# A change to a kernel

A Trainium2 kernel in Tile. Each change is traced through the code before it is run; then its result is given, and at the end why.

## The inputs

From the reference program:

~~~python
kernel_name = 'mk_adaln_d2_jaxref_r4_f5a8ec'
~~~

The reference program's inputs, by name, type and shape:

~~~text
L0_attn_x: float32 [1, 2048, 512]
L0_attn_Wq: float32 [512, 512]
L0_attn_bq: float32 [512]
L0_attn_Wk: float32 [512, 64]
L0_attn_bk: float32 [64]
L0_attn_Wv: float32 [512, 64]
L0_attn_bv: float32 [64]
L0_attn_Wo: float32 [512, 512]
L0_attn_bo: float32 [512]
L0_ffn_gate_weight: float32 [64, 512]
L0_ffn_gate_up_proj: float32 [64, 384, 512]
L0_ffn_down_proj: float32 [64, 512, 192]
L0_ffn_similarity: float32 [64, 64]
L0_c: float32 [1, 512]
L0_wmod: float32 [512, 3072]
L1_attn_Wq: float32 [512, 512]
L1_attn_bq: float32 [512]
L1_attn_Wkv: float32 [512, 256]
L1_attn_bkv: float32 [256]
L1_attn_Wo: float32 [512, 512]
L1_attn_bo: float32 [512]
L1_ffn_SU_ug: float32 [512]
L1_ffn_SU_dp: float32 [2048]
L1_ffn_Wscale_ug: float32 [4096]
L1_ffn_Wscale_dp: float32 [512]
L1_ffn_W_up: float32 [2048, 512]
L1_ffn_W_gate: float32 [2048, 512]
L1_ffn_W_down: float32 [512, 2048]
L1_c: float32 [1, 512]
L1_wmod: float32 [512, 3072]
~~~

## The kernel

This version passes the check below. Parts that the changes do not touch are left out, as marked.

~~~python
import math
from contextlib import ExitStack, nullcontext
import numpy as np
import concourse.bacc as bacc
import concourse.bass as bass
import concourse.tile as tile
from concourse import mybir
from concourse._compat import with_exitstack
from concourse.bass_utils import run_bass_kernel_spmd
F32 = mybir.dt.float32
F16 = mybir.dt.float16
I32 = mybir.dt.int32
# ... lines 13 to 16 left out
PSUM = bass.MemoryType.PSUM
DRAM = bass.MemoryType.DRAM
P = 128
T = 2048
NT = T // P
D = 512
KC = D // P
HD = 32
# ... lines 25 to 27 left out
NWIN = 32
TQ = 32 * (NWIN - 1) + 64
TQT = -(-TQ // P)
E = 64
TOPK = 8
FI = 192
FB = FI - P
ROOM = (
    440, 384, 352, 344, 332, 320, 312, 312, 304, 296, 292, 288, 284, 280, 276, 268,
    260, 256, 252, 252, 248, 248, 240, 240, 232, 228, 220, 220, 212, 204, 200, 184,
)
_TILES = [-(-n // P) for n in ROOM]
FIRST = [2 * sum(_TILES[: r // 2]) + (r % 2) * _TILES[r // 2] for r in range(E)]
# ... lines 41 to 48 stand in the diff
def _hadamard(n):
    h = np.ones((1, 1), np.float32)
    while h.shape[0] < n:
        h = np.block([[h, h], [h, -h]])
    return h.astype(np.float32)
def _constants():
    p = np.arange(P)
    parts = {}
    parts["ident"] = np.eye(P)
    parts["had"] = _hadamard(P)
    rot = np.zeros((P, P))
    ev = np.arange(0, P, 2)
    rot[ev + 1, ev] = -1.0
    rot[ev, ev + 1] = 1.0
    parts["rot"] = rot
    parts["ltri"] = p[:, None] < p[None, :]
# ... lines 65 to 67 left out
    parts["mask0"] = np.where(p[None, :] <= p[:, None], 0.0, NEG)
    parts["mask1"] = np.concatenate([np.where(win & ((k >= 16) | (p[:, None] >= 64)), 0.0, NEG), meta], axis=1)
    parts["mask2"] = np.concatenate([np.where(win, 0.0, NEG), meta], axis=1)
    parts["iota"] = np.tile(np.arange(NJ), (P, 1))
    parts["tok"] = np.arange(NT)[None, :] * P + p[:, None]
    parts["tok1"] = parts["tok"] + 1
    parts["none"] = T + p[:, None] + 1
    e, r = p % E, np.arange(E)
    parts["own"] = e[:, None]
    parts["away"] = r[None, :] - e[:, None]
    parts["id2"] = r[None, :] == e[:, None]
    parts["upto"] = (p[:, None] < E) & (p[:, None] < e[None, :])
    parts["expert"] = np.tile(e[:, None], (1, P))
    parts["last"] = (E - 1 - e)[:, None]
    parts["lastrow"] = np.tile(E - 1 - r, (P, 1))
    parts["room"] = np.tile(np.repeat(ROOM, 2), (P, 1))
    parts["base"] = np.tile(np.array(FIRST) * P, (P, 1))
    at = 0
    for name, a in parts.items():
        _COLS[name] = (at, at + a.shape[1])
        at += a.shape[1]
    return np.ascontiguousarray(np.concatenate([a.astype(np.float32) for a in parts.values()], axis=1))
def _rope_tables():
    inv = (1.0 / np.float32(10000.0) ** (np.arange(0, HD, 2, dtype=np.float32) / np.float32(HD))).astype(np.float32)
    ang = np.arange(T, dtype=np.float32)[:, None] * inv[None, :]
    rows = (np.arange(P) % HD) // 2
    return np.ascontiguousarray(np.stack([np.cos(ang).T[rows], np.sin(ang).T[rows]]).astype(np.float32))
_CONST = _constants()
_ROPE = _rope_tables()
@with_exitstack
def block_kernel(ctx: ExitStack, tc: tile.TileContext, t: dict, out: bass.AP):
# ... lines 99 to 105 stand in the diff
        shape[axis] = n
        return a.to_broadcast(shape)
    const = ctx.enter_context(tc.tile_pool(name="const", bufs=1))
    xpool = ctx.enter_context(tc.tile_pool(name="xres", bufs=1))
    dram = ctx.enter_context(tc.tile_pool(name="scratch", bufs=1, space=DRAM))
    small = ctx.enter_context(tc.tile_pool(name="small", bufs=4))
    cst = const.tile([P, _CONST.shape[1]], F32, tag="cst", name="cst")
    nc.sync.dma_start(out=cst, in_=t["const"])
    def con(name):
        a, b = _COLS[name]
        return cst[:, a:b]
    ident, had, rot = con("ident"), con("had"), con("rot")
    iota = con("iota")
    x_sb = xpool.tile([P, NT, D], F32, tag="x", name="x_sb")
    for i in range(NT):
        (nc.sync if i % 2 else nc.scalar).dma_start(out=x_sb[:, i, :], in_=t["x"][i * P : (i + 1) * P, :])
# ... lines 122 to 125 left out
    h_d = dram.tile([T + P, D + E], F32, tag="h_d", name="h_d")
    wd_d = dram.tile([P, FC, D], F32, tag="wd_d", name="wd_d")
    sums = [dram.tile([T + P, D], F32, tag=f"sum{k}", name=f"sum{k}") for k in range(NSUM)]
    def load(pool, key, shape, eng=None):
        a = pool.tile(shape, F32, tag=key, name=key)
        (eng or nc.sync).dma_start(out=a, in_=t[key])
        return a
# ... lines 133 to 140 left out
    def modulate(layer, want, pool, wpool, psum, ptag="ps"):
# ... lines 142 to 145 left out
        for n, kind in want.items():
# ... lines 147 to 149 left out
            if kind == "col":
# ... lines 151 to 171 left out
    def normed(tiles, pool, tag):
        n = len(tiles)
        mv = small.tile([P, n, 2], F32, tag="mv", name=f"mv_{tag}_{tiles[0]}")
        for a, i in enumerate(tiles):
            st = small.tile([P, 6], F32, tag="st", name=f"st_{tag}_{i}")
            V.bn_stats(st, x_sb[:, i, :])
# ... lines 178 to 182 left out
        for a, i in enumerate(tiles):
            xn = pool.tile([P, D], F32, tag="xn", name=f"xn_{tag}_{i}")
            V.tensor_scalar(xn, x_sb[:, i, :], mv[:, a, 0:1], rs[:, a : a + 1], ALU.subtract, ALU.mult)
            got.append(xn)
        return got
    def normed_T(tiles, hT, c0, scale, shift, pool, psum, tag, ptag="ps", keep=None):
        xs = normed(tiles, pool, tag)
        if keep is not None:
            for i, xn in zip(tiles, xs):
                nc.sync.dma_start(out=keep[i * P : (i + 1) * P, 0:D], in_=xn)
        n = len(tiles) * P
        for c in range(KC):
            ps = psum.tile([P, D], F32, tag=ptag, name=f"nT_{tag}_{tiles[0]}_{c}")
            for a, xn in enumerate(xs):
                TE.transpose(ps[:, a * P : (a + 1) * P], xn[:, c * P : (c + 1) * P], ident)
            if c % 2:
                S.activation(hT[:, c, c0 : c0 + n], ps[:, :n], AF.Identity, bias=shift[:, c : c + 1], scale=scale[:, c : c + 1])
            else:
                V.tensor_scalar(hT[:, c, c0 : c0 + n], ps[:, :n], scale[:, c : c + 1], shift[:, c : c + 1], ALU.mult, ALU.add)
    modp = ctx.enter_context(tc.tile_pool(name="modp", bufs=1))
    want = {0: "col", 1: "col", 2: "gate", 3: "col", 4: "col", 5: "gate"}
# ... lines 204 to 221 stand in the diff
        wk = load(ap, "L0_Wk", [P, KC, P])
        wv = load(ap, "L0_Wv", [P, KC, 64])
        wo = load(ap, "L0_Wo", [P, KC, D], nc.scalar)
        bq = load(ap, "L0_bq", [P, KC])
        bk = load(ap, "L0_bk", [P, 1])
        bv = load_row(ap, "L0_bv", 64)
        bo = load_row(ap, "L0_bo", D)
        qT = kp.tile([P, KC, TQ], F32, tag="qT", name="qT")
        kbd = kp.tile([P, 4, TQ], F32, tag="kbd", name="kbd")
        vbd = kp.tile([P, NWIN, 66], F32, tag="vbd", name="vbd")
        G.memset(kbd, 0.0)
        G.memset(vbd, 0.0)
        V.memset(vbd[0:64, :, 32], 1.0)
        V.memset(vbd[64:128, :, 65], 1.0)
        with tc.tile_pool(name="a0h", bufs=1) as hp, tc.tile_pool(name="a0w", bufs=1) as wp, tc.tile_pool(
            name="a0n", bufs=5
        ) as np_, tc.tile_pool(name="a0ps", bufs=6, space=PSUM) as psA:
            m0 = modulate(0, want, modp, wp, psA)
            widen(m0[2], wp, "02")
            widen(m0[5], wp, "05")
            for k in range(KC):
                V.tensor_tensor(wo[:, k, :], wo[:, k, :], m0[2], ALU.mult)
            V.tensor_tensor(bo, bo, m0[2], ALU.mult)
            hT = hp.tile([P, KC, TQT * P], F32, tag="hT", name="hT0")
            for g in range(0, TQT, 4):
                normed_T(list(range(g, min(g + 4, TQT))), hT, g * P, m0[1], m0[0], np_, psA, "a0")
            third = TQ // 3
            for n in range(3):
                cols = slice(n * third, (n + 1) * third)
                ps = psA.tile([P, D], F32, tag="ps", name=f"k0_{n}")
                for k in range(KC):
                    mm(ps[:, :third], wk[:, k, :], hT[:, k, cols], k == 0, k == KC - 1)
                for b in range(4):
                    r = slice(32 * b, 32 * b + 32)
                    V.tensor_scalar(kbd[r, b, cols], ps[r, :third], bk[r, :], None, ALU.add)
                for c in range(KC):
                    ps = psA.tile([P, D], F32, tag="ps", name=f"q0_{n}_{c}")
# ... lines 259 to 261 left out
            for n8 in range(0, NWIN, 8):
                ps = psA.tile([P, 8, HD], F32, tag="ps", name=f"v0_{n8}")
                for a in range(8):
                    q0 = 32 * (n8 + a)
                    for g in range(2):
                        r = slice(64 * g, 64 * g + 64)
                        for k in range(KC):
                            mm(ps[r, a, :], hT[:, k, q0 : q0 + 64], wv[:, k, 32 * g : 32 * g + 32], k == 0, k == KC - 1)
                for g in range(2):
                    r = slice(64 * g, 64 * g + 64)
                    V.tensor_tensor(
                        vbd[r, n8 : n8 + 8, 33 * g : 33 * g + 32],
                        ps[r, :, :],
# ... lines 275 to 280 stand in the diff
            name="p_m", bufs=2, space=PSUM
        ) as p_m:
            probs, heads = {}, {}
            def soft0(m, hf):
                s = p_s.tile([P, 8, 64], F32, tag="s", name=f"s0_{m}_{hf}")
                for c2 in range(2):
                    for w in range(2):
                        q0 = 32 * (2 * m + w)
                        mm(
                            s[64 * w : 64 * w + 64, 4 * c2 : 4 * c2 + 4, :],
                            qT[:, 2 * hf + c2, q0 : q0 + 64],
                            kbd[:, :, q0 : q0 + 64],
# ... lines 293 to 299 left out
            def value0(m, hf):
                pr = probs.pop((m, hf))
                pt = p_t.tile([P, 4, P], F32, tag="t", name=f"pt0_{m}_{hf}")
                for j in range(4):
                    TE.transpose(pt[:, j, :], pr[:, 2 * j : 2 * j + 2, :], ident)
# ... lines 305 to 317 left out
                    heads[m] = sp.tile([P, 16, HD], F32, tag="os", name=f"os0_{m}")
                V.tensor_tensor(heads[m][:, 8 * hf : 8 * hf + 8, :], o[:, :, 0:32], bc(rc, 2, HD), ALU.mult)
            def project(i, o_sb, w_sb, sp, p_m, tag):
                oT = p_m.tile([P, KC, P], F32, tag="m", name=f"oT_{tag}_{i}")
                flat = o_sb.rearrange("p h d -> p (h d)")
                for c in range(KC):
                    TE.transpose(oT[:, c, :], flat[:, c * P : (c + 1) * P], ident)
                oTs = sp.tile([P, KC, P], F32, tag="oTs", name=f"oTs_{tag}_{i}")
                S.copy(oTs, oT)
                po = p_m.tile([P, D], F32, tag="m", name=f"po_{tag}_{i}")
                for c in range(KC):
                    mm(po, oTs[:, c, :], w_sb[:, c, :], c == 0, c == KC - 1)
# ... lines 330 to 337 stand in the diff
                nc.sync.dma_start(
                    out=sums[k].rearrange("(p r) d -> p r d", p=P), in_=bc(zero, 1, (T + P) // P)
                )
            for b in range(2):
                nc.sync.dma_start(out=sim[E * b : E * b + E, :], in_=t["L0_sim"])
            off = rn.tile([P, E], F32, tag="off", name="off", bufs=1)
            V.tensor_scalar(off, con("id2"), -1.0, 1.0, ALU.mult, ALU.add)
            V.tensor_tensor(sim, sim, off, ALU.mult)
            V.tensor_tensor(sim, sim, con("id2"), ALU.add)
            V.memset(ones16, 1.0)
            V.tensor_copy(ident16, ident)
            V.tensor_copy(ltri16, con("ltri"))
            V.tensor_copy(iota8, bc(iota, 2, TOPK))
            later = {}
            def route(m, a):
                g = m - 3
                def logits():
                    hT = rn.tile([P, KC, D], F32, tag="hT", name=f"hTr_{g}", bufs=1)
                    normed_T(list(range(g, g + 4)), hT, 0, m0[4], m0[3], rn, p_m, "f0", "m", h_d)
                    lg = p_m.tile([P, 4, E], F32, tag="m", name=f"lg_{g}")
                    for b in range(4):
                        for c in range(KC):
                            mm(lg[:, b, :], hT[:, c, b * P : (b + 1) * P], gw[:, c, :], c == 0, c == KC - 1)
                    mx = small.tile([P, 4], F32, tag="lmx", name=f"lmx_{g}")
                    V.tensor_reduce(mx, lg, X, ALU.max)
                    V.tensor_tensor(pb[:, g : g + 4, :], lg, bc(mx, 2, E), ALU.subtract)
                def choose():
                    p4 = pb[:, g : g + 4, :]
# ... lines 366 to 370 left out
                    t4 = rn.tile([P, 4, TOPK], F32, tag="t4", name=f"t4_{g}", bufs=2)
                    V.memset(t4, -1.0)
                    left = rn.tile([P, 2, 4, E], F32, tag="left", name=f"left_{g}", bufs=1)
                    for b in range(4):
                        i = g + b
                        V.max(top[:, i, :], pb[:, i, :])
                        V.tensor_copy(t4[:, b, 0:4], top[:, i, 0:4])
                        V.match_replace(left[:, 0, b, :], t4[:, b, :], pb[:, i, :], -1.0)
                        V.match_replace(left[:, 1, b, :], top[:, i, :], pb[:, i, :], -1.0)
                    for c in range(2):
                        V.tensor_scalar(sel[:, g : g + 4, c, :], left[:, c], 0.0, None, ALU.is_lt)
                    st = p_m.tile([P, D], F32, tag="m", name=f"st_{g}")
                    for b in range(4):
                        mm(st[0:E, b * P : (b + 1) * P], sel[:, g + b, 1, :], ident16)
                    S.copy(selT[:, g * P : (g + 4) * P], st[0:E, :])
# ... lines 386 to 389 left out
                    V.tensor_tensor(p4, p4, sel[:, g : g + 4, 1, :], ALU.mult)
                    V.tensor_tensor(p4, p4, bc(t4s, 2, E), ALU.mult)
                    st = p_m.tile([P, 2, P], F32, tag="m", name=f"spT_{g}")
                    for b in range(2):
                        i = g + 2 * b
                        TE.transpose(st[:, b, :], pb[:, i : i + 2, :].rearrange("p i e -> p (i e)"), ident)
                    S.copy(pT[:, g // 2 : g // 2 + 2, :], st)
                later.setdefault(a + 1, []).append(logits)
                later.setdefault(a + 2, []).append(choose)
            units = [(m, hf) for m in range(NT) for hf in range(2)]
            for a in range(len(units) + 4):
                if a < len(units):
                    soft0(*units[a])
                if 0 < a <= len(units):
                    m, hf = units[a - 1]
                    value0(m, hf)
                    if hf == 1:
                        project(m, heads.pop(m), wo, sp, p_m, "a0")
                        if m % 4 == 3:
                            route(m, a)
                for step in later.pop(a, ()):
                    step()
    su_dp = load(l1, "L1_su_dp", [P, FC])
    ws_dp = load_row(l1, "L1_ws_dp", D)
    bo1 = load_row(l1, "L1_bo", D)
    order = rp.tile([1, E], I32, tag="order", name="order")
    gidx2 = rp.tile([P, MORE], I32, tag="gidx2", name="gidx2")
    tidx = rp.tile([P, ST], I32, tag="tidx", name="tidx")
    more = rp.tile([P, 1], I32, tag="more", name="more")
    s8 = rp.tile([P, NT, TOPK], F32, tag="s8", name="s8")
    tlf = rp.tile([P, NT, TOPK], F16, tag="tlf", name="tlf")
    paf = rp.tile([P, NT, TOPK], F16, tag="paf", name="paf")
    rank_more = rp.tile([P, MORE], F32, tag="rank_more", name="rank_more")
    served = ExitStack()
    ew = served.enter_context(tc.tile_pool(name="ew", bufs=4))
    st_ = {}
    def gather(dst, src, idx):
        return G.indirect_dma_start(
            out=dst, out_offset=None, in_=src[:, :], in_offset=bass.IndirectOffsetOnAxis(ap=idx, axis=0)
        )
    def fetch_w(r):
        after = tc.issue_after(st_["fetched"].ins) if "fetched" in st_ else nullcontext()
        with after:
            row = nc.values_load(order[0:1, r : r + 1], engines=(nc.sync.engine,), min_val=0, max_val=(E - 1) * P)
            w1 = ew.tile([P, KC, 2 * FI], F32, tag="w1", name=f"w1_{r}")
            nc.sync.dma_start(out=w1.rearrange("p k f -> p (k f)"), in_=t["L0_gu"][bass.ds(row, P), :])
            w2 = ew.tile([P, 2, D], F32, tag="w2", name=f"w2_{r}")
            nc.sync.dma_start(out=w2[:, 0, :], in_=t["L0_dn"][bass.ds(row, P), 0:D])
            h = slice(64 * (r % 2), 64 * (r % 2) + 64)
            st_["fetched"] = nc.sync.dma_start(out=w2[h, 1, :], in_=t["L0_dn"][bass.ds(row, FB), D:])
        st_[r] = {"w": (w1, w2)}
    with tc.tile_pool(name="rw", bufs=1) as rw, tc.tile_pool(name="rh", bufs=3) as rh:
        with tc.tile_pool(name="p_q", bufs=3, space=PSUM) as p_q, tc.tile_pool(
            name="p_b", bufs=1, space=PSUM
        ) as p_b:
            id2, own = con("id2"), con("own")
            cnt = p_q.tile([P, 2, E], F32, tag="q", name="cnt")
            for i in range(NT):
                mm(cnt, ones16, sel[:, i], i == 0, i == NT - 1)
# ... lines 449 to 453 left out
            V.tensor_tensor(cand, sim, first, ALU.mult)
# ... lines 455 to 470 left out
            map16 = rw.tile([P, E], F16, tag="map16", name="map16")
            V.tensor_copy(map16, map2)
            selm = rw.tile([P, NT, E], F16, tag="selm", name="selm")
            acc = rw.tile([P, NT + 1, E], F16, tag="acc", name="acc")
            V.memset(acc[:, 0, :], 0.0)
            pf = p_b.tile([P, 2, D], F32, tag="pf", name="pf")
            for h in range(2):
                ms = p_q.tile([P, 8, E], F32, tag="q", name=f"ms_{h}")
                for i in range(8):
                    c0 = (8 * h + i) * P
                    mm(ms[:, i, :], selT[:, c0 : c0 + P], map16[0:E, :])
# ... lines 482 to 484 left out
            for i in range(NT):
                r = slice(E * (i // 8), E * (i // 8) + E)
                o = pf[r, (i % 8) // 4, (i % 4) * P : (i % 4 + 1) * P]
                mm(o, selm[:, i, :], ltri16, True, False)
                mm(o, acc[:, i, :], ones16, False, True)
            mT = p_b.tile([P, 2, D], F32, tag="mT", name="mT")
            for h in range(2):
                for b in range(2):
                    c0 = (2 * h + b) * D
                    mm(mT[E * h : E * h + E, b, :], map16[0:E, :], selT[:, c0 : c0 + D])
# ... lines 495 to 499 left out
            V.tensor_scalar(kcol, nq[:, E : E + 1], float(E), con("last"), ALU.mult, ALU.add)
# ... lines 501 to 513 left out
            TE.transpose(mps, map2, ident)
# ... lines 515 to 522 left out
            for a in range(NT // 2):
                for b in range(2):
                    r = slice(E * b, E * b + E)
                    mm(pws[b][:, a, :], pT[r, a, :], mapr[r, :])
            for b in range(2):
                S.copy(pw[:, b:NT:2, :], pws[b])
            nc.sync.dma_start(out=h_d[0:T, D:].rearrange("(i p) e -> p i e", p=P), in_=pw)
# ... lines 530 to 553 left out
            t8 = rw.tile([P, NT, TOPK], I32, tag="t8", name="t8")
            t8b = rw.tile([P, NT, TOPK], I32, tag="t8b", name="t8b")
            tps = p_b.tile([P, ST], F32, tag="tps", name="tps")
            n = 0
            for b in range(2):
# ... lines 559 to 564 left out
                for i in range(4):
                    TE.transpose(tv[:, i].rearrange("p h e -> p (h e)"), vT[:, i * P : (i + 1) * P], ident)
                for h in range(2):
                    i0 = 8 * h + 4 * b
                    i4 = slice(i0, i0 + 4)
# ... lines 570 to 577 left out
                    for i in range(i0, i0 + 4):
                        hr = rh.tile([P, P, TOPK], F16, tag="hr", name=f"hr_{i}")
                        V.tensor_tensor(hr, iota8[:, 0:P, :], bc(paf[:, i, :], 1, P), ALU.is_equal)
                        S.activation(hr, hr, AF.Copy, scale=con("tok1")[:, i : i + 1])
                        hc = rh.tile([P, ST, TOPK], F16, tag="hc", name=f"hc_{i}")
                        V.tensor_tensor(hc, iota8[:, 0:ST, :], bc(tlf[:, i, :], 1, ST), ALU.is_equal)
                        for k in range(TOPK):
                            mm(tps, hr[:, :, k], hc[:, :, k], n == 0, n == NT * TOPK - 1)
# ... lines 586 to 588 left out
            V.scalar_tensor_tensor(tidx, tps, -1.0, hole, ALU.add, ALU.add)
# ... lines 590 to 593 left out
            V.tensor_scalar(le, iota[0:E, 0:MORE], end[0:E, :], None, ALU.is_ge)
            eps_ = p_q.tile([P, MORE], F32, tag="q", name="eps_")
            mm(eps_, ones[0:E, :], le)
            of = rw.tile([E, MORE], F32, tag="of", name="of")
            V.tensor_scalar(of, eps_[0:E, :], own[0:E, :], rank[0:E, :], ALU.is_equal, ALU.mult)
            V.tensor_scalar(gidx2, eps_, float(E - 1), float(P), ALU.min, ALU.mult)
            V.tensor_scalar(gidx2, gidx2, con("tok")[:, 0:1], None, ALU.add)
            rps = p_q.tile([P, MORE], F32, tag="q", name="rps")
            mm(rps, ones[0:E, :], of)
            V.tensor_copy(rank_more, rps)
            m1 = modulate(1, want, modp, rw, p_q, "q")
    choosing.close()
    ex = served.enter_context(tc.tile_pool(name="ex", bufs=4))
# ... lines 607 to 632 stand in the diff
                ps = []
# ... lines 634 to 640 stand in the diff
                V.tensor_tensor(o[:, 0:n], o[:, 0:n], ps[1][:, 0:n], ALU.mult)
                hA.append(o)
            ps = []
            r_ = slice(0, 64 * len(ws))
            for u in range(2):
                b = p_g.tile([P, D], F32, tag="g", name=f"gub{u}_{r}")
# ... lines 647 to 676 stand in the diff
                out_offset=bass.IndirectOffsetOnAxis(ap=idx, axis=0),
                in_=yo,
                in_offset=None,
                compute_op=ALU.add,
            )
# ... lines 682 to 696 stand in the diff
            V.tensor_tensor(bo1, bo1, m1[2], ALU.mult)
            V.tensor_tensor(ws_dp, ws_dp, m1[5], ALU.mult)
            V.tensor_scalar(ws_dp, ws_dp, 1.0 / math.sqrt(INTER), None, ALU.mult)
        def wd_step(cb):
            cols = slice(64 * cb, 64 * cb + 64)
            a = h1.tile([P, FC, 64], F32, tag="wda", name=f"wda_{cb}", bufs=2)
            b = h1.tile([P, FC, 64], F32, tag="wdb", name=f"wdb_{cb}", bufs=2)
            nc.sync.dma_start(out=a, in_=t["L1_Wdown"][:, :, cols])
            src, dst = a, b
            h = 1
            while h < FC:
                x = src.rearrange("p (n two h) m -> p n two (h m)", two=2, h=h)
                y = dst.rearrange("p (n two h) m -> p n two (h m)", two=2, h=h)
                V.tensor_tensor(y[:, :, 0, :], x[:, :, 0, :], x[:, :, 1, :], ALU.add)
                V.tensor_tensor(y[:, :, 1, :], x[:, :, 0, :], x[:, :, 1, :], ALU.subtract)
                src, dst = dst, src
                h *= 2
                if h in (4, FC):
# ... lines 715 to 721 stand in the diff
        def beside():
            gates()
            yield
            for cb in range(8):
                yield from wd_step(cb)
            while True:
                yield
# ... lines 729 to 761 stand in the diff
            V.tensor_copy(at, iota[:, bass.ds(j, 1)])
            V.tensor_scalar(at, at, float(ST), None, ALU.add)
            eq = h1.tile([P, NT, TOPK], F32, tag="ssm", name="eq")
            V.tensor_scalar(eq, tlf, at, None, ALU.is_equal)
            e16 = h1.tile([P, NT, TOPK], F16, tag="e16", name="e16")
# ... lines 767 to 773 stand in the diff
            tx = ex.tile([P, 1], I32, tag="tx", name="tx")
            th = ex.tile([P, 1], F32, tag="th", name="th")
            V.tensor_scalar(th, ps, 0.0, con("none"), ALU.is_equal, ALU.mult)
            V.scalar_tensor_tensor(tx, ps, -1.0, th, ALU.add, ALU.add)
            rj = ex.tile([P, 1], F32, tag="rj", name="rj")
            V.tensor_copy(rj, rank_more[:, bass.ds(j, 1)])
            gx = ex.tile([P, 1], I32, tag="gx", name="gx")
            V.tensor_copy(gx, gidx2[:, bass.ds(j, 1)])
            w1 = ew.tile([P, KC, 2 * FI], F32, tag="w1", name="w1_m")
# ... lines 783 to 798 stand in the diff
        wo = load(ap, "L1_Wo", [P, KC, D], nc.scalar)
        for k in range(KC):
            V.tensor_tensor(wo[:, k, :], wo[:, k, :], m1[2], ALU.mult)
        qT = ap.tile([P, KC, T], F32, tag="qT1", name="qT1")
        kT = ap.tile([P, T], F32, tag="kT1", name="kT1")
        va = ap.tile([P, NT, P], F32, tag="va", name="va")
        vs = ap.tile([P, NT, P], F32, tag="vs", name="vs")
        v2 = ap.tile([80, NT, 2, P], F32, tag="v2", name="v2")
        with tc.tile_pool(name="b1", bufs=1) as bp, tc.tile_pool(name="b1h", bufs=2) as hp, tc.tile_pool(
            name="b1n", bufs=5
        ) as np_, tc.tile_pool(name="cb", bufs=4) as cb, tc.tile_pool(name="b1ps", bufs=8, space=PSUM) as psA:
            wq = load(bp, "L1_Wq", [P, KC, D])
            wk = load(bp, "L1_Wk", [P, KC, P])
            wv = load(bp, "L1_Wv", [P, KC, P])
            bq = load(bp, "L1_bq", [P, KC])
            bk = load(bp, "L1_bk", [P, 1])
            bv = load_row(bp, "L1_bv", P)
            for g in range(NT // 4):
# ... lines 817 to 823 stand in the diff
                cos = hp.tile([P, D], F32, tag="cos", name=f"cos_{g}")
                sin = hp.tile([P, D], F32, tag="sin", name=f"sin_{g}")
                cols = slice(g * D, (g + 1) * D)
                nc.sync.dma_start(out=cos, in_=t["rope"][0][:, cols])
                nc.scalar.dma_start(out=sin, in_=t["rope"][1][:, cols])
                tiles = list(range(4 * g, 4 * g + 4))
                normed_T(tiles, hT, 0, m1[1], m1[0], np_, psA, "a1")
                for c in range(-1, KC):
                    ps = psA.tile([P, D], F32, tag="ps", name=f"q1_{g}_{c}")
                    for k in range(KC):
                        w = wk[:, k, :] if c < 0 else wq[:, k, c * P : (c + 1) * P]
                        mm(ps, w, hT[:, k, :], k == 0, k == KC - 1)
# ... lines 836 to 840 left out
                    pr = psA.tile([P, D], F32, tag="ps", name=f"rot_{g}_{c}")
                    mm(pr, ident, by_cos, True, False)
# ... lines 843 to 845 left out
                ps = psA.tile([P, 4, P], F32, tag="ps", name=f"v1_{g}")
# ... lines 847 to 849 left out
                g4 = slice(4 * g, 4 * g + 4)
# ... lines 851 to 861 left out
        with tc.tile_pool(name="s1", bufs=2) as sp, tc.tile_pool(name="q_s", bufs=4, space=PSUM) as p_s, tc.tile_pool(
            name="q_t", bufs=2, space=PSUM
        ) as p_t, tc.tile_pool(name="q_o", bufs=1, space=PSUM) as p_o:
            for i in range(NT):
                G.tensor_tensor(x_sb[:, i, :], x_sb[:, i, :], bo1, ALU.add)
            W = P + 64
            keys, prs, pts_, outs = {}, {}, {}, {}
            def window(i):
                kw = sp.tile([P, 2, W + 16], F32, tag="kw", name=f"kw_{i}")
                for a in range(2):
                    e = i * P + 64 * (a + 1)
                    G.tensor_copy(kw[:, a, 0:W], kT[:, e - W : e])
                G.tensor_copy(kw[:, :, W:], bc(kT[:, 0:16], 1, 2))
                return kw
            def scores(i, jp):
# ... lines 877 to 880 left out
                for j in (2 * jp, 2 * jp + 1):
                    prs[i, j] = sp.tile([P, 4, W + 16], F32, tag="pr1", name=f"pr1_{i}_{j}", bufs=5)
                    sm = small.tile([P, 4], F32, tag="sm1", name=f"sm1_{i}_{j}", bufs=6)
                    prs[i, j, "sum"] = sm
                for cp in range(2):
# ... lines 886 to 888 left out
                    for c2 in range(2):
                        for a in range(2):
                            for j, s in ss.items():
                                r = slice(32 * j, 32 * j + 32)
# ... lines 893 to 898 left out
                    for c2 in range(2):
                        for j, s in ss.items():
# ... lines 901 to 913 left out
                            S.activation(
# ... lines 915 to 919 left out
                                accum_out=prs[i, j, "sum"][:, c : c + 1],
                            )
                for j in (2 * jp, 2 * jp + 1):
                    sm = prs.pop((i, j, "sum"))
                    V.reciprocal(sm, sm)
                    for c in range(4):
                        G.tensor_scalar(prs[i, j][:, c, :nk], prs[i, j][:, c, :nk], sm[:, c : c + 1], None, ALU.mult)
            def turn(i, jp):
                if jp == 0:
                    pts_[i] = sp.tile([P, 2, 4, D], F32, tag="pts1", name=f"pts1_{i}")
                for j in (2 * jp, 2 * jp + 1):
                    pr = prs.pop((i, j))
                    for b in range(1 if i == 0 else 2):
                        n = 80 if b else P
                        pt = p_t.tile([P, 4, P], F32, tag="t", name=f"pt1_{i}_{j}_{b}")
                        for c in range(4):
                            TE.transpose(pt[0:n, c, :], pr[:, c, b * P : b * P + n], ident)
                        (S.copy if b else V.tensor_copy)(
                            pts_[i][0:n, b, j, :], pt[0:n].rearrange("p c q -> p (c q)")
                        )
            def values(i):
                o = p_o.tile([P, 4, P], F32, tag="o", name=f"o1_{i}")
                pts = pts_.pop(i).rearrange("p b j (c q) -> p b j c q", c=4)
                for a in range(2):
                    q = slice(64 * a, 64 * a + 64)
                    if i == 0:
                        parts = [(va[:, 0, :], pts[:, 0])]
                    else:
                        parts = [((vs if a else va)[:, i - 1 + a, :], pts[:, 0]), (v2[:, i, a, :], pts[0:80, 1])]
                    for n, (v, pt) in enumerate(parts):
                        for j in range(4):
                            r = slice(32 * j, 32 * j + 32)
                            mm(o[r, :, q], v[:, r], pt[:, j, :, q], n == 0, n == len(parts) - 1)
                outs[i] = sp.tile([P, 4, P], F32, tag="oTs", name=f"oTs_{i}")
                S.copy(outs[i], o)
            def out1(i):
                oTs = outs.pop(i)
# ... lines 957 to 959 left out
                V.tensor_tensor(x_sb[:, i, :], x_sb[:, i, :], po, ALU.add)
            units = [(i, jp) for i in range(NT) for jp in range(2)]
            for a in range(len(units) + 2):
# ... lines 963 to 967 left out
                if 1 <= a <= len(units):
                    turn(*units[a - 1])
                if done is not None:
                    out1(done)
    with tc.tile_pool(name="f1", bufs=1) as fp, tc.tile_pool(name="f1n", bufs=5) as np_, tc.tile_pool(
        name="f1h", bufs=2
    ) as hp, tc.tile_pool(name="f1a", bufs=3) as ap, tc.tile_pool(name="f_t", bufs=2, space=PSUM) as p_t, tc.tile_pool(
        name="f_u", bufs=1, space=PSUM
    ) as p_u, tc.tile_pool(name="f_o", bufs=1, space=PSUM) as p_o:
# ... lines 977 to 982 left out
        wsu = load(fp, "L1_ws_up", [P, FC])
        wsg = load(fp, "L1_ws_gate", [P, FC])
        su = load(fp, "L1_su_ug", [P, KC])
# ... lines 986 to 991 left out
        def ffn_in(g):
# ... lines 993 to 995 left out
            src, dst = hT, xh
            h = 1
            while h < KC:
                a = src.rearrange("p (n two h) m -> p n two (h m)", two=2, h=h)
                b = dst.rearrange("p (n two h) m -> p n two (h m)", two=2, h=h)
                G.tensor_tensor(b[:, :, 0, :], a[:, :, 0, :], a[:, :, 1, :], ALU.add)
                G.tensor_tensor(b[:, :, 1, :], a[:, :, 0, :], a[:, :, 1, :], ALU.subtract)
                src, dst = dst, src
                h *= 2
            for c in range(KC):
                ps = p_t.tile([P, D], F32, tag="ps", name=f"xh_{g}_{c}")
                mm(ps, had, src[:, c, :])
# ... lines 1008 to 1010 left out
        for g in range(NT // 4):
            pos = [p_o.tile([P, D], F32, tag=f"o{a}", name=f"y1_{4 * g + a}") for a in range(4)]
            acts = {}
            def down1(f):
                act = acts.pop(f)
# ... lines 1016 to 1035 left out
            for a in range(4):
                i = 4 * g + a
                ot = ap.tile([P, D], F32, tag="ot", name=f"ot_{i}")
                V.tensor_tensor(ot, x_sb[:, i, :], pos[a], ALU.add)
                nc.sync.dma_start(out=out[i * P : (i + 1) * P, :], in_=ot)
def _layouts(a):
    def rows(w):
        k, m = w.shape
        return w.reshape(k // P, P, m).transpose(1, 0, 2)
    def cols(v):
        return v.reshape(-1, P).T
    d = {"const": _CONST, "rope": _ROPE, "x": a["L0_attn_x"].reshape(T, D)}
# ... lines 1048 to 1051 left out
    d["L0_Wq"] = rows(a["L0_attn_Wq"])
    d["L0_Wk"] = rows(np.concatenate([wk, wk], axis=1))
    d["L0_Wv"] = rows(a["L0_attn_Wv"])
    d["L0_Wo"] = rows(a["L0_attn_Wo"])
# ... lines 1056 to 1059 left out
    d["L0_gate"] = rows(a["L0_ffn_gate_weight"].T)
    d["L0_sim"] = a["L0_ffn_similarity"]
    gu = a["L0_ffn_gate_up_proj"].transpose(0, 2, 1)
    d["L0_gu"] = gu.reshape(E, KC, P, 2 * FI).transpose(0, 2, 1, 3).reshape(E * P, KC * 2 * FI)
    dn = a["L0_ffn_down_proj"].transpose(0, 2, 1)
    d["L0_dn"] = np.stack([dn[:, :P], np.tile(dn[:, P:], (1, 2, 1))], axis=2).reshape(E * P, 2 * D)
    d["L1_Wq"] = rows(a["L1_attn_Wq"].reshape(D, 4, 4, HD).transpose(0, 2, 1, 3).reshape(D, D))
    d["L1_bq"] = cols(a["L1_attn_bq"].reshape(4, 4, HD).transpose(1, 0, 2).reshape(D))
    d["L1_Wk"] = rows(a["L1_attn_Wkv"][:, :P])
    d["L1_Wv"] = rows(a["L1_attn_Wkv"][:, P:])
    d["L1_bk"] = cols(a["L1_attn_bkv"][:P])
    d["L1_bv"] = a["L1_attn_bkv"][P:]
    d["L1_Wo"] = rows(a["L1_attn_Wo"].reshape(4, 4, HD, D).transpose(1, 0, 2, 3).reshape(D, D))
# ... lines 1073 to 1080 left out
    d["L1_Wdown"] = rows(a["L1_ffn_W_down"].T)
    return {k: np.ascontiguousarray(v) for k, v in d.items()}
def kernel(**inputs):
# ... lines 1084 to 1089 left out
    out = nc.dram_tensor("out_0", (T, D), F32, kind="ExternalOutput").ap()
# ... lines 1091 to 1093 left out
    return r.results[0]["out_0"].reshape(1, T, D)
~~~

## The check

Each version is built for the chip and then run in the instruction-level simulator with its race detector on. The run must end, and the outputs must be finite and agree with the reference within bounds. A version can fail by a data race, a semaphore race, a deadlock, NaN or inf, wrong values, a read of memory that it has not written, or a refusal by the build. The simulator fills memory that was never written with NaN and refuses most reads of bytes that still belong to an earlier tile. Tile gives a tile its slot at its first write; tiles of one tag take their slots in the order in which the code first writes them, while other ready work may be reordered; a deadlock over slots is found when the kernel is built. The race detector takes semaphore waits and drains, with what follows from them, as order. Queue order serves between TensorE's matmuls and transposes, except in the row-tile case below; on another engine it does not order a compute instruction's write after an earlier compute instruction's read, whatever the distance. It also counts as data races, when nothing orders them, two engines on one PSUM bank and 32-partition quadrant, reads included; two matmuls from different row tiles of one tiling mode into one bank and quadrant; and two Pool instructions in which different Q7 cores both read or both write the same 16 partitions, the cores being counted from each operand's start partition. A wait on an engine's compute instruction covers its earlier compute instructions. Most reads of SBUF or PSUM bytes last written under another tensor's name are refused, padding included.

## Change 1, to the kernel above

~~~diff
--- before.py
+++ after.py
@@ -41,8 +41,9 @@
 ST = 2 * sum(_TILES)
 MORE = (T * TOPK + E * (P - 1)) // P
 NJ = 192
-NSUM = 6
-LATE = 24
+NSUM = 5
+LATE = 23
+NX = 12
 INTER = 2048
 FC = INTER // P
 _COLS = {}
@@ -99,7 +100,7 @@
     nc = tc.nc
     V, S, G, TE = nc.vector, nc.scalar, nc.gpsimd, nc.tensor
     def mm(o, lhsT, rhs, start=True, stop=True):
-        TE.matmul(o, lhsT, rhs, start=start, stop=stop)
+        return TE.matmul(o, lhsT, rhs, start=start, stop=stop)
     def bc(ap, axis, n):
         a = ap.unsqueeze(axis)
         shape = list(a.shape)
@@ -204,18 +205,10 @@
     l1 = ctx.enter_context(tc.tile_pool(name="l1", bufs=1))
     routed = ExitStack()
     rp = routed.enter_context(tc.tile_pool(name="rt", bufs=1))
-    choosing = ExitStack()
-    rq = choosing.enter_context(tc.tile_pool(name="rq", bufs=1, side="right"))
-    pb = rq.tile([P, NT, E], F32, tag="pb", name="pb")
+    xring = rp.tile([P, NX, D + E], F32, tag="xring", name="xring")
+    G.memset(xring, 0.0)
     top = rp.tile([P, NT, TOPK], F32, tag="top", name="top")
-    sel = rq.tile([P, NT, 2, E], F16, tag="sel", name="sel")
-    selT = rq.tile([E, T], F16, tag="selT", name="selT")
-    pT = rq.tile([P, NT // 2, P], F32, tag="pT", name="pT")
-    gw = load(rq, "L0_gate", [P, KC, E])
-    sim = rq.tile([P, E], F32, tag="sim", name="sim")
     ones16 = rp.tile([P, P], F16, tag="ones16", name="ones16")
-    ident16 = rq.tile([P, P], F16, tag="ident16", name="ident16")
-    ltri16 = rq.tile([P, P], F16, tag="ltri16", name="ltri16")
     iota8 = rp.tile([P, NJ, TOPK], F16, tag="iota8", name="iota8")
     with tc.tile_pool(name="a0", bufs=1) as ap, tc.tile_pool(name="a0k", bufs=1) as kp:
         wq = load(ap, "L0_Wq", [P, KC, D], nc.scalar)
@@ -275,6 +268,16 @@
                         bc(bv[r, 32 * g : 32 * g + 32], 1, 8),
                         ALU.add,
                     )
+        choosing = ExitStack()
+        rq = choosing.enter_context(tc.tile_pool(name="rq", bufs=1, side="right"))
+        pb = rq.tile([P, NT, E], F32, tag="pb", name="pb")
+        sel = rq.tile([P, NT, 2, E], F16, tag="sel", name="sel")
+        selT = rq.tile([E, T], F16, tag="selT", name="selT")
+        pT = rq.tile([P, NT // 2, P], F32, tag="pT", name="pT")
+        gw = load(rq, "L0_gate", [P, KC, E])
+        sim = rq.tile([P, E], F32, tag="sim", name="sim")
+        ident16 = rq.tile([P, P], F16, tag="ident16", name="ident16")
+        ltri16 = rq.tile([P, P], F16, tag="ltri16", name="ltri16")
         with tc.tile_pool(name="rn", bufs=4) as rn, tc.tile_pool(name="a0s", bufs=2) as sp, tc.tile_pool(name="p_s", bufs=2, space=PSUM) as p_s, tc.tile_pool(
             name="p_t", bufs=2, space=PSUM
         ) as p_t, tc.tile_pool(name="p_o", bufs=2, space=PSUM) as p_o, tc.tile_pool(
@@ -330,8 +333,7 @@
                 V.tensor_tensor(x_sb[:, i, :], x_sb[:, i, :], po, ALU.add)
             for i in range(NT):
                 G.tensor_tensor(x_sb[:, i, :], x_sb[:, i, :], bo, ALU.add)
-            zero = rq.tile([P, D], F32, tag="zero", name="zero")
-            G.memset(zero, 0.0)
+            zero = xring[:, 0, 0:D]
             nc.sync.dma_start(out=h_d[T:, 0:D], in_=zero)
             nc.sync.dma_start(out=h_d[T:, D:], in_=zero[:, 0:E])
             for k in range(NSUM):
@@ -607,26 +609,28 @@
     with tc.tile_pool(name="h1", bufs=1) as h1, tc.tile_pool(name="p_x", bufs=2, space=PSUM) as p_x, tc.tile_pool(
         name="p_g", bufs=3, space=PSUM
     ) as p_g, tc.tile_pool(name="p_y", bufs=3, space=PSUM) as p_y:
+        def in_turn():
+            return tc.issue_after(st_["pe"].ins) if "pe" in st_ else nullcontext()
         def fetch_x(r):
             st_[r]["xg"] = []
             for b in range(_TILES[r // 2]):
-                xg = ex.tile([P, D + E], F32, tag="xg", name=f"xg_{r}_{b}", bufs=12)
+                xg = xring[:, st_.setdefault("slot", 0) % NX, :]
+                st_["slot"] += 1
                 m = min(P, -(-(ROOM[r // 2] - b * P) // 16) * 16)
                 gather(xg[0:m, :], h_d, tidx[0:m, FIRST[r] + b : FIRST[r] + b + 1])
                 st_[r]["xg"].append(xg)
         def x_T(r, xs, n):
             xT = ex.tile([P, KC, 440], F32, tag="xT", name=f"xT_{r}", bufs=2)
-            for c in range(KC):
+            def chunk(c):
                 xp = p_x.tile([P, D], F32, tag="xp", name=f"xp_{r}_{c}")
                 for b, xg in enumerate(xs):
-                    m = min(P, n - b * P)
-                    TE.transpose(xp[:, b * P : b * P + m], xg[0:m, c * P : (c + 1) * P], ident[0:m, 0:m])
+                    st_["pe"] = TE.transpose(xp[:, b * P : (b + 1) * P], xg[:, c * P : (c + 1) * P], ident)
                 sc, sh = m0[4][:, c : c + 1], m0[3][:, c : c + 1]
                 if c % 2:
                     S.activation(xT[:, c, 0:n], xp[:, 0:n], AF.Identity, bias=sh, scale=sc)
                 else:
                     V.tensor_scalar(xT[:, c, 0:n], xp[:, 0:n], sc, sh, ALU.mult, ALU.add)
-            return xT
+            return xT, chunk
         def gate_up(r, ws, xTs, n):
             hA = []
             for h, (w1, xT) in enumerate(zip(ws, xTs)):
@@ -634,7 +638,7 @@
                 for u in range(2):
                     a = p_g.tile([P, D], F32, tag="g", name=f"gu{u}_{r}_{h}")
                     for c in range(KC):
-                        mm(a[:, 0:n], w1[:, c, FI * u : FI * u + P], xT[:, c, 0:n], c == 0, c == KC - 1)
+                        st_["pe"] = mm(a[:, 0:n], w1[:, c, FI * u : FI * u + P], xT[:, c, 0:n], c == 0, c == KC - 1)
                     ps.append(a)
                 o = ex.tile([P, 440], F32, tag="hA", name=f"hA_{r}_{h}")
                 S.activation(o[:, 0:n], ps[0][:, 0:n], AF.Silu)
@@ -647,30 +651,28 @@
                 for c in range(KC):
                     for h, (w1, xT) in enumerate(zip(ws, xTs)):
                         w = w1[:, c, FI * u + P : FI * u + FI]
-                        mm(b[64 * h : 64 * h + 64, 0:n], w, xT[:, c, 0:n], c == 0, c == KC - 1)
+                        st_["pe"] = mm(b[64 * h : 64 * h + 64, 0:n], w, xT[:, c, 0:n], c == 0, c == KC - 1)
                 ps.append(b)
             hB = ex.tile([P, 440], F32, tag="hB", name=f"hB_{r}", bufs=2)
             S.activation(hB[r_, 0:n], ps[0][r_, 0:n], AF.Silu)
             last = V.tensor_tensor(hB[r_, 0:n], hB[r_, 0:n], ps[1][r_, 0:n], ALU.mult)
             return hA, hB, last
-        def down(r, ws, hA, hB, n, shares, put):
-            for s in range(0, n, P):
-                m = min(P, n - s)
-                ys = []
-                for h, w2 in enumerate(ws):
-                    y = p_y.tile([P, D], F32, tag="y", name=f"y_{r}_{h}_{s}")
-                    mm(y[0:m, :], hA[h][:, s : s + m], w2[:, 0, :], True, False)
-                    ys.append(y)
-                for h, w2 in enumerate(ws):
-                    rows = slice(64 * h, 64 * h + 64)
-                    mm(ys[h][0:m, :], hB[rows, s : s + m], w2[rows, 1, :], False, True)
-                for h in range(len(ws)):
-                    b = s // P
-                    yo = ex.tile([P, D], F32, tag="yo", name=f"yo_{r}_{h}_{s}", bufs=8)
-                    V.scalar_tensor_tensor(
-                        yo[0:m, :], ys[h][0:m, :], shares[h][0:m, b : b + 1], m0[5][0:m, :], ALU.mult, ALU.mult
-                    )
-                    put(h, b, m, yo)
+        def down(r, s, ws, hA, hB, n, shares, put):
+            m, b = min(P, n - s), s // P
+            at = [64 * h if m <= 64 else 0 for h in range(len(ws))]
+            ys = []
+            for h, w2 in enumerate(ws):
+                y = p_y.tile([P, D], F32, tag="y", name=f"y_{r}_{h}_{s}")[at[h] : at[h] + m, :]
+                mm(y, hA[h][:, s : s + m], w2[:, 0, :], True, False)
+                ys.append(y)
+            for h, w2 in enumerate(ws):
+                rows = slice(64 * h, 64 * h + 64)
+                st_["pe"] = mm(ys[h], hB[rows, s : s + m], w2[rows, 1, :], False, True)
+            for h in range(len(ws)):
+                rows = slice(at[h], at[h] + m)
+                yo = ex.tile([P, D], F32, tag="yo", name=f"yo_{r}_{h}_{s}", bufs=8)[rows, :]
+                V.scalar_tensor_tensor(yo, ys[h], shares[h][rows, b : b + 1], m0[5][rows, :], ALU.mult, ALU.mult)
+                put(h, b, m, yo)
         def add_rows(k, yo, idx):
             G.indirect_dma_start(
                 out=sums[k][:, :],
@@ -682,15 +684,17 @@
         def to_sums(q):
             def put(h, b, m, yo):
                 col = FIRST[2 * q + h] + b
-                add_rows(4 + h if q >= LATE else 2 * h + b % 2, yo[0:m, :], tidx[0:m, col : col + 1])
+                k = st_.setdefault("sum", 0)
+                st_["sum"] += 1
+                add_rows(3 + h if q >= LATE else k % 3, yo, tidx[0:m, col : col + 1])
             return put
-        def merge(i):
-            for k2 in range(0, 4, 2):
-                a = h1.tile([P, 2, D], F32, tag="mg", name=f"mg_{i}_{k2}", bufs=2)
-                for k in range(2):
-                    nc.sync.dma_start(out=a[:, k, :], in_=sums[k2 + k][i * P : (i + 1) * P, :])
-                for k in range(2):
-                    V.tensor_tensor(x_sb[:, i, :], x_sb[:, i, :], a[:, k, :], ALU.add)
+        def earlier(i):
+            a = h1.tile([P, 2, D], F32, tag="wda", name=f"sa_{i}", bufs=2)
+            b = h1.tile([P, D], F32, tag="wdb", name=f"sb_{i}", bufs=2)
+            parts = [a[:, 0, :], a[:, 1, :], b]
+            for k, part in enumerate(parts):
+                nc.sync.dma_start(out=part, in_=sums[k][i * P : (i + 1) * P, :])
+            return parts
         def gates():
             widen(m1[2], h1, "12")
             widen(m1[5], h1, "15")
@@ -715,7 +719,8 @@
                     yield
             for c8 in range(0, FC, 8):
                 ps = p_x.tile([P, 8, 64], F32, tag="xp", name=f"wdh_{cb}_{c8}")
-                mm(ps, had, src[:, c8 : c8 + 8, :])
+                with in_turn():
+                    st_["pe"] = mm(ps, had, src[:, c8 : c8 + 8, :])
                 V.tensor_tensor(dst[:, c8 : c8 + 8, :], ps, bc(ws_dp[:, cols], 1, 8), ALU.mult)
             nc.sync.dma_start(out=wd_d[:, :, cols], in_=dst)
             yield
@@ -729,33 +734,49 @@
         side = beside()
         NQ = len(ROOM)
         def turn(q):
+            steps = []
             for r in (2 * q, 2 * q + 1):
-                st_[r]["xT"] = x_T(r, st_[r]["xg"], ROOM[q])
+                st_[r]["xT"], chunk = x_T(r, st_[r]["xg"], ROOM[q])
                 wc = ex.tile([P, 4], F32, tag="wc", name=f"wc_{r}", bufs=6)
                 for b, xg in enumerate(st_[r]["xg"]):
                     m = min(P, ROOM[q] - b * P)
-                    V.tensor_copy(wc[0:m, b : b + 1], xg[0:m, D + r : D + r + 1])
+                    to = 64 * (r % 2) if m <= 64 else 0
+                    V.tensor_copy(wc[to : to + m, b : b + 1], xg[0:m, D + r : D + r + 1])
                 st_[r]["share"] = wc
-        for r in range(4):
+                steps += [lambda f=chunk, c=c: f(c) for c in range(KC)]
+            return steps
+        def take(steps, n):
+            with in_turn():
+                for _ in range(min(n, len(steps))):
+                    steps.pop(0)()
+        for r in range(2):
             fetch_x(r)
-        turn(0)
+        take(turn(0), 2 * KC)
+        for r in range(2, 4):
+            fetch_x(r)
         for q in range(NQ):
             two = [st_[2 * q], st_[2 * q + 1]]
+            late = [2 * (q - LATE - 1), 2 * (q - LATE - 1) + 1] if q > LATE else []
+            late = [(i, earlier(i)) for i in late]
             if q + 2 < NQ:
                 for r in (2 * q + 4, 2 * q + 5):
                     fetch_w(r)
                     fetch_x(r)
-            hA, hB, last = gate_up(q, [s["w"][0] for s in two], [s["xT"] for s in two], ROOM[q])
-            if q + 1 < NQ:
-                turn(q + 1)
-            down(q, [s["w"][1] for s in two], hA, hB, ROOM[q], [s["share"] for s in two], to_sums(q))
+            with in_turn():
+                hA, hB, last = gate_up(q, [s["w"][0] for s in two], [s["xT"] for s in two], ROOM[q])
+            steps = turn(q + 1) if q + 1 < NQ else []
+            take(steps, 2)
+            for s in range(0, ROOM[q], P):
+                with in_turn():
+                    down(q, s, [a["w"][1] for a in two], hA, hB, ROOM[q], [a["share"] for a in two], to_sums(q))
+                take(steps, 2)
+            take(steps, 2 * KC)
             with tc.issue_after(last.ins):
                 for _ in range(2):
                     next(side)
-                if q > LATE:
-                    late = range(NT * (q - LATE - 1) // (NQ - LATE - 1), NT * (q - LATE) // (NQ - LATE - 1))
-                    for i in late:
-                        merge(i)
+                for i, parts in late:
+                    for part in parts:
+                        V.tensor_tensor(x_sb[:, i, :], x_sb[:, i, :], part, ALU.add)
         n_more = nc.values_load(more[0:1, 0:1], min_val=0, max_val=MORE)
         with tc.For_i(0, n_more, 1) as j:
             at = ex.tile([P, 1], F32, tag="at", name="at")
@@ -767,7 +788,7 @@
             V.tensor_tensor(e16, eq, bc(con("tok1"), 2, TOPK), ALU.mult)
             ps = p_x.tile([P, 1], F32, tag="xp", name="tps2")
             for i in range(NT):
-                hr = h1.tile([P, P, TOPK], F16, tag="mg", name=f"hr2_{i}", bufs=2)
+                hr = h1.tile([P, P, TOPK], F16, tag="e8", name=f"hr2_{i}", bufs=2)
                 V.tensor_tensor(hr, iota8[:, 0:P, :], bc(paf[:, i, :], 1, P), ALU.is_equal)
                 for k in range(TOPK):
                     mm(ps, hr[:, :, k], e16[:, i, k : k + 1], i + k == 0, i * TOPK + k == NT * TOPK - 1)
@@ -783,16 +804,18 @@
             gather(w1.rearrange("p k f -> p (k f)"), t["L0_gu"], gx)
             w2 = ew.tile([P, 2, D], F32, tag="w2", name="w2_m")
             gather(w2.rearrange("p k f -> p (k f)"), t["L0_dn"], gx)
-            xg = ex.tile([P, D + E], F32, tag="xg", name="xg_m", bufs=12)
+            xg = xring[:, 0, :]
             gather(xg, h_d, tx)
             oh = ex.tile([P, E], F32, tag="oh", name="oh", bufs=2)
             V.tensor_scalar(oh, iota[:, 0:E], rj, None, ALU.is_equal)
             V.tensor_tensor(oh, oh, xg[:, D:], ALU.mult)
             wj = ex.tile([P, 1], F32, tag="wj", name="wj")
             V.tensor_reduce(wj, oh, X, ALU.add)
-            xT = x_T("m", [xg], P)
+            xT, chunk = x_T("m", [xg], P)
+            for c in range(KC):
+                chunk(c)
             hA, hB, _ = gate_up("m", [w1], [xT], P)
-            down("m", [w2], hA, hB, P, [wj], lambda h, b, m, yo: add_rows(5, yo, tx))
+            down("m", 0, [w2], hA, hB, P, [wj], lambda h, b, m, yo: add_rows(NSUM - 1, yo, tx))
     served.close()
     routed.close()
     with tc.tile_pool(name="a1", bufs=1) as ap:
@@ -817,7 +840,7 @@
                 for i in range(4 * g, 4 * g + 4):
                     a = cb.tile([P, 2, D], F32, tag="sum", name=f"sum_{i}")
                     for k in range(2):
-                        (nc.scalar if k else nc.sync).dma_start(out=a[:, k, :], in_=sums[4 + k][i * P : (i + 1) * P, :])
+                        (nc.scalar if k else nc.sync).dma_start(out=a[:, k, :], in_=sums[NSUM - 2 + k][i * P : (i + 1) * P, :])
                     for k in range(2):
                         V.tensor_tensor(x_sb[:, i, :], x_sb[:, i, :], a[:, k, :], ALU.add)
                 hT = hp.tile([P, KC, D], F32, tag="hT", name=f"hT1_{g}")
~~~

### Trace

**1. The hunks, in order.**
- Constants: NSUM 6→5, LATE 24→23, new NX=12.
- `mm` returns its instruction.
- `xring` [P,12,576] F32 (27,648 B per partition) goes into `rp` and is memset. The `rq` pool (right side) opens after the first attention phase.
- `zero` becomes `xring[:, 0, 0:D]`.
- `in_turn` makes PE edges. `fetch_x` uses ring slots. `x_T` transposes whole 128-row blocks and returns a step function.
- `gate_up` records `st_["pe"]`.
- `down` handles one block s. It places expert h at partition 64h where m ≤ 64.
- `to_sums` rotates sums 0..2, with sums 3 and 4 late. `earlier` replaces `merge` and uses tags wda and wdb.
- wdh is put in turn. The main loop interleaves steps.
- The dynamic loop uses tag "e8", ring slot 0 and sum 4. Layer 1 reads sums 3 and 4.

**2. Names and return values.** `x_T` now returns a pair, and both callers unpack two values. `lambda f=chunk, c=c: f(c)` binds per iteration. `choosing` is assigned before `choosing.close()`, and `pb`, `gw` and `sim` before `route`. `st_["slot"]` is set by `setdefault` before `+= 1`, and `st_["sum"]` likewise. Closed.

**3. Ring trips.** The tiles per expert are 4 for ROOM 440, 3 for 384 to 260 (sixteen entries), and 2 for 256 to 184 (fifteen).
- Experts 0 and 1 take slots 0..7. `take(turn(0), 2 * KC)` traces all eight chunk calls, and the wc copies are traced inside `turn`.
- Experts 2 and 3 take 8..11, 0 and 1. The wait is on transposes already traced.
- At q=0, experts 4 and 5 take 2..7 while slots 8..11, 0 and 1 still wait for turn(1). There are 12 live blocks, none twice.
- At q=1, experts 6 and 7 take 8..11, 0 and 1. The `take` calls of q=0 emptied turn(1).
- From there at most 6+6 blocks are live; at the end 4+4.

No slot is overwritten in trace order before its readers are traced. The hardware order comes from Tile's tracking on `xring`.

**4. Does the wider transpose read unwritten bytes?** `xg[:, c * P : (c + 1) * P]` reads 128 rows, while the gather writes only m rounded up to 16 (64 rows for 440, b=3). `G.memset(xring, 0.0)` precedes everything under the same tensor name. Later leftovers are finite `h_d` rows. The extra columns land in xp past n and are not read, since `xp[:, 0:n]` is used. Four blocks make 512 columns, exactly one bank. Closed by the memset line.

**5. `zero` as slot 0.** The DMAs that fill `h_d[T:]` and `sums` read slot 0 in layer 0. The first gather into slot 0 is traced much later and is a tracked overwrite. All five sums are zeroed by the loop over NSUM.

**6. Shifted placement.** For 440, b=3: m=56, so the odd expert sits at 64..119.
- The copy `wc[to : to + m, b : b + 1]` reads partitions 0..55 and writes 64..119. It has one input, so no pair of inputs differs in quadrant.
- In `down`, `ys[h]`, `shares[h][rows]` and `m0[5][rows]` all start at 64. The share was written at that place because `64 * (r % 2)` equals `64 * h` for the same m rule (r = 2q+h).
- For 352, b=2: m=96, so both sides use 0.
- For 260: m=4, at 64..67.

There is one PSUM tensor input, which VectorE may take. Closed.

**7. Matmuls at column 64.** The first uses K=128 with output at 64; the second uses `hB[64:128]` with output at 64. The Trainium skill's TensorE page takes the row position from where lhsT/rhs start and the column position from where the output starts, at 0/32/64/96, so 64 is legal for both. Start and accumulate address the same columns and quadrants, so the bits cleared by the first are those it sets for the second. The two experts use separate banks. Do different row tiles of one mode meet in a bank? Within one y the pair is a full 128-row matmul and one 64-row tile, which differ in tiling mode. The next use of the bank waits for VectorE's read. Closed.

**8. Scatter from partition 64.** `add_rows(k, yo, tidx[0:m, ...])` has data at 64 and indices at 0. Rows pair by position, m on each side. The DMA itself moves the data, so no Q7 lane mapping applies to yo. Whether the builder wants equal start partitions is not shown; nothing printed demands it.

**9. Sums.** For q ≤ 22, `k % 3` gives sums 0..2. For q ≥ 23, `3 + h` gives sums 3 and 4. `earlier` first runs at q=24, after every trace write to 0..2. Its tiles are 0,1 at q=24, 8,9 at q=28 and 14,15 at q=31: sixteen, each once. The dynamic loop adds to 4, and layer 1 reads `NSUM - 2 + k` = 3, 4. Repeated accumulates into one sum are ordered by Tile's tracking of that tensor. The total is complete.

**10. Do wda/wdb collide?** `wd_step` yields at h=4, at h=16 and at the end: 3 × 8, plus one for gates, makes 25 resumes. Two per q finish it by q=12, before q=24. Then two tiles i take both buffers of each tag. They are read by the VectorE adds at the end of the same q, before the next `earlier`. Sizes: wda is 4 KiB either way, and wdb at 2 KiB fits its 4 KiB slot.

**11. Could the new PE edges close a cycle?** Each edge points to an earlier-traced matmul or transpose. Slots:
- xp (2) is freed by S or V.
- y (3) takes two per `down`, each freed by the scaling before reuse.
- xT (2) for q+1 first writes after `gate_up(q)` in PE order.
- wdh waits for its Wdown load, which on the sync queue may sit behind `fetch_w` for q+2. That waits for `down(q)`, earlier on PE.
- The `earlier` DMAs wait for adds of q ≤ 22 and VectorE adds of q−1; neither needs weights of q+2.
- On Pool, gathers for q+2 wait for turn(q), traced before.

No backward wait is found.

**12. Dynamic loop.** `xring[:, 0, :]` is filled on all 128 rows by `gather(xg, h_d, tx)`. `down("m", 0, ...)` has m=128, place 0, and `wj[rows, 0:1]`. "e8" is 2 KiB × 2 and needs no other tile. `in_turn` is not used inside the loop. Closed.

**13. Space.** The ring moves from `ex` to `rp`, so the expert phase is about level, less 4 KiB for "mg" to "e8". Attention phase 1 gains 27,648 B and loses rq: pb, sel, selT and pT at 4 KiB each, gw 1 KiB, three small tiles and zero 2 KiB, near 20 KB; net about +8 KB. Phase 2 and routing gain about 25.6 KB. Phase 2's large printed holders include x 32 KiB, ring 27 KiB, qT and kbd 16.5 KiB each, vbd 8.25 KiB, weights about 21 KiB and rq about 18 KiB; the score tiles and the constant width are partly left out. The total cannot be formed, so a refusal is possible but not shown.

**14. Weighing.** No certain fault was found. The riskiest new access is the full-row transpose of partly gathered slots, closed by `G.memset(xring, 0.0)`; next are the partition-64 pieces, closed by the matching `to`/`at` rule. What remains is SBUF room with the ring alive through layer 0. The forecast is a pass.

Verdict before the run: it passes the check (chance of passing: 77 in 100).

### Result

The version passed the check. It also gave the right result on a Trainium2 chip.

## Why change 1 passed

A near version was refused by the build:

~~~text
ValueError: Not enough space for pool "a0w" with 20 kb per partition, max_allocated=0 in MemoryType.SB. There was 19.8125 kb per partition left
  Pool allocated at kernel.py:239
  line 1114, in kernel: block_kernel(tc, aps, out)
~~~

From that version to this one:

~~~diff
--- before.py
+++ after.py
@@ -208,16 +208,6 @@
     xring = rp.tile([P, NX, D + E], F32, tag="xring", name="xring")
     G.memset(xring, 0.0)
-    choosing = ExitStack()
-    rq = choosing.enter_context(tc.tile_pool(name="rq", bufs=1, side="right"))
-    pb = rq.tile([P, NT, E], F32, tag="pb", name="pb")
     top = rp.tile([P, NT, TOPK], F32, tag="top", name="top")
-    sel = rq.tile([P, NT, 2, E], F16, tag="sel", name="sel")
-    selT = rq.tile([E, T], F16, tag="selT", name="selT")
-    pT = rq.tile([P, NT // 2, P], F32, tag="pT", name="pT")
-    gw = load(rq, "L0_gate", [P, KC, E])
-    sim = rq.tile([P, E], F32, tag="sim", name="sim")
     ones16 = rp.tile([P, P], F16, tag="ones16", name="ones16")
-    ident16 = rq.tile([P, P], F16, tag="ident16", name="ident16")
-    ltri16 = rq.tile([P, P], F16, tag="ltri16", name="ltri16")
     iota8 = rp.tile([P, NJ, TOPK], F16, tag="iota8", name="iota8")
     with tc.tile_pool(name="a0", bufs=1) as ap, tc.tile_pool(name="a0k", bufs=1) as kp:
@@ -279,4 +269,14 @@
                         ALU.add,
                     )
+        choosing = ExitStack()
+        rq = choosing.enter_context(tc.tile_pool(name="rq", bufs=1, side="right"))
+        pb = rq.tile([P, NT, E], F32, tag="pb", name="pb")
+        sel = rq.tile([P, NT, 2, E], F16, tag="sel", name="sel")
+        selT = rq.tile([E, T], F16, tag="selT", name="selT")
+        pT = rq.tile([P, NT // 2, P], F32, tag="pT", name="pT")
+        gw = load(rq, "L0_gate", [P, KC, E])
+        sim = rq.tile([P, E], F32, tag="sim", name="sim")
+        ident16 = rq.tile([P, P], F16, tag="ident16", name="ident16")
+        ltri16 = rq.tile([P, P], F16, tag="ltri16", name="ltri16")
         with tc.tile_pool(name="rn", bufs=4) as rn, tc.tile_pool(name="a0s", bufs=2) as sp, tc.tile_pool(name="p_s", bufs=2, space=PSUM) as p_s, tc.tile_pool(
             name="p_t", bufs=2, space=PSUM
@@ -334,6 +334,5 @@
             for i in range(NT):
                 G.tensor_tensor(x_sb[:, i, :], x_sb[:, i, :], bo, ALU.add)
-            zero = rq.tile([P, D], F32, tag="zero", name="zero")
-            G.memset(zero, 0.0)
+            zero = xring[:, 0, 0:D]
             nc.sync.dma_start(out=h_d[T:, 0:D], in_=zero)
             nc.sync.dma_start(out=h_d[T:, D:], in_=zero[:, 0:E])
@@ -751,7 +750,9 @@
                 for _ in range(min(n, len(steps))):
                     steps.pop(0)()
-        for r in range(4):
+        for r in range(2):
             fetch_x(r)
         take(turn(0), 2 * KC)
+        for r in range(2, 4):
+            fetch_x(r)
         for q in range(NQ):
             two = [st_[2 * q], st_[2 * q + 1]]
~~~

The place that the message names is SBUF room in the first attention phase, where `a0w` is live with `a0`, `a0k`, `a0h` and the new 27,648 B `xring`. The near version opened `rq` before those pools. The build refused `a0w`: 20 kb wanted, 19.8125 kb left, short by 0.1875 KiB (192 B).

Here `choosing = ExitStack()` and its `rq` stand after the block that holds `a0w`, so `rq` is not live there. Its printed tiles in the near version add up to 20,224 B (19.75 KiB), 2,048 B of them `zero`, which is now `zero = xring[:, 0, 0:D]`. By these sizes the 2,048 B of `zero` would cover the 192 B that `a0w` lacks, but `a0n`, opened after `a0w` in the same `with`, holds five `xn` slots of 2,048 B and so needs at least 10,240 B more. The later opening of `rq` is therefore likely the move that is needed; each alone is not run. That the pools must fit together is the message's rule.

The diff also removes an ordering fault that the refusal hid. With `for r in range(4):` before `take(turn(0), 2 * KC)`, experts 0 and 1 fill slots 0 to 7. Experts 2 and 3, with six blocks, take 8 to 11, 0 and 1, so slots 0 and 1 would be overwritten in trace order before `turn(0)` reads them. That would likely give wrong values; it is not run. Now the second loop, `for r in range(2, 4):`, follows that `take`.

The trace in hindsight. Step 3 closed the ring order with the right slots, and step 13 saw that the first phase loses `rq`, but it left the space doubt open. One figure there is off: "net about +8 KB" is 27,648 − 20,224 = 7,424 B. Its phase 2 gain of 25.6 KB, from 27,648 − 2,048 = 25,600 B, recounts. Step 13 also says the total rests partly on left-out lines; the pass settles that every phase fits. Step 8 left open whether an indirect DMA accepts data from partition 64 with indices from 0. The build and the chip run settle that it does for this kernel.

To carry over. When a rotating buffer is moved into a long-lived pool, check which pools are live beside it in every earlier phase, and walk its slots through the prologue to see that readers are traced before a slot is refilled.
